# A change to a kernel

A Trainium2 kernel in raw Bass. Each change is traced through the code before it is run; then its result is given, and at the end why.

## The inputs

From the reference program:

~~~python
kernel_name = 'mk_vit_tower_d1_tok_img1024_r4_e6463e'
~~~

The reference program's inputs, by name, type and shape:

~~~text
x: float32 [16, 256, 256, 1]
L0_tok_Wa: float32 [1024, 1]
L0_tok_ba: float32 [1]
L0_tok_Wd1: float32 [3072, 3]
L0_tok_bd1: float32 [3]
L0_tok_Wd2: float32 [12288, 3]
L0_tok_bd2: float32 [3]
L0_tok_Wd3: float32 [49152, 3]
L0_tok_bd3: float32 [3]
L0_attn_Wq: float32 [256, 256]
L0_attn_Wk: float32 [256, 256]
L0_attn_Wv: float32 [256, 256]
L0_attn_Wo: float32 [256, 256]
L0_ffn_wf: float32 [256, 256]
L0_ffn_uf: float32 [256, 256]
L0_ffn_bf: float32 [256]
L0_ffn_wi: float32 [256, 256]
L0_ffn_ui: float32 [256, 256]
L0_ffn_bi: float32 [256]
L0_ffn_wc: float32 [256, 256]
L0_ffn_uc: float32 [256, 256]
L0_ffn_bc: float32 [256]
L0_ffn_wo: float32 [256, 256]
L0_ffn_uo: float32 [256, 256]
L0_ffn_bo: float32 [256]
L0_ffn_in_c: float32 [256]
~~~

## The kernel

This version passes the check below. Parts that the changes do not touch are left out, as marked.

~~~python
from contextlib import ExitStack
import numpy as np
# ... lines 3 to 8 stand in the diff
AX_X = mybir.AxisListType.X
P = 128
IMAGES = 16
S = 256
D = 256
HEADS = 16
DH = D // HEADS
TILES = S // P
KT = D // P
IMG = TILES * D
# ... lines 19 to 23 left out
QK_ROWS = len(Q_BLOCKS) * DH
# ... lines 25 to 28 left out
XW = BR * BC
# ... lines 30 to 33 left out
GROUPS = 4
LOGITS = 3 * GROUPS
# ... lines 36 to 42 stand in the diff
PV_GROUPS = 4
JOBS = ["XT1", "MT", "Q", "K", "WO", "V", "SUM", "XT2", "F", "I", "G", "X"]
JOB_BANK = {"XT1": 0, "MT": 1, "Q": 0, "K": 1, "WO": 0, "V": 1, "SUM": 0, "XT2": 1, "F": 0, "I": 1, "G": 0, "X": 1}
# ... lines 46 to 48 left out
HALF_AT = {"F": 0, "X": 1}
# ... lines 50 to 59 left out
    bank = JOB_BANK[job]
# ... lines 61 to 69 left out
        self.par = t % 2
        looped = k is not None
        self.front = looped or t < IMAGES
        self.middle = looped or 1 <= t <= IMAGES
        self.back = looped or t >= 2
        self.pair = looped or t // 2 + 1 < PAIRS
        self.next_front = looped or t + 1 < IMAGES
    def has(self, job):
        if job == "SUM":
            return self.pair and self.par == 0
        if job == "MT":
            return self.middle
        return self.front if job in FRONT else self.back
    def at(self, count):
        if self.k is None:
            return count(self.t)
        return self.k * (count(self.t + 2) - count(self.t)) + count(self.t)
def wait(eng, sem, slot, count):
    if slot.k is None and count(slot.t) <= 0:
        return
    assert count(slot.t) > 0
    eng.wait_ge(sem, slot.at(count))
def all_slots(eng, body):
    for t in range(FIRST_LOOPED):
        body(Slot(t))
    with eng.Fori(0, LOOPS) as k:
        for s in range(2):
# ... lines 97 to 103 stand in the diff
            return ctx.enter_context(nc.sbuf_tensor(name, shape, dt))
        def ps(name, shape):
# ... lines 106 to 114 stand in the diff
        k_parts = sb("k_parts", [P, 3, 2, S], BF16)
# ... lines 116 to 128 stand in the diff
        neg_max = sb("neg_max", [P, TILES, HEADS])
        neg_max_parts = sb("neg_max_parts", [P, TILES, MAX_PARTS, HEADS], BF16)
        max_rows = sb("max_rows", [MAX_PARTS * HEADS, S], BF16)
# ... lines 132 to 159 left out
        neg_half = sb("neg_half", [P, TILES])
        eps = sb("eps", [P, TILES])
        spare = sb("spare", [P, 1])
        stage = ps("stage", [P, 2, 512])
        s1 = ps("s1", [P, 2, 512])
        s2 = ps("s2", [P, 2, 512])
        pv = ps("pv", [P, 2, 2, S])
        consts_set = sem("consts_set")
        pool_set = sem("pool_set")
        pads_set = sem("pads_set")
        dve_set = sem("dve_set")
        tok_in = sem("tok_in")
        tokw_in = sem("tokw_in")
# ... lines 173 to 178 stand in the diff
        dots_done = sem("dots_done")
        tok_small = sem("tok_small")
# ... lines 181 to 184 left out
        stage_emptied = [sem("stage_emptied0"), sem("stage_emptied1")]
# ... lines 186 to 193 left out
        pv_done, inv_ready, attn_ready = sem("pv_done"), sem("inv_ready"), sem("attn_ready")
# ... lines 195 to 203 left out
        pre_ready, tanh_ready = sem("pre_ready"), sem("tanh_ready")
        out_even, out_odd = sem("out_even"), sem("out_odd")
        stored = sem("stored")
        block = ctx.enter_context(nc.Block())
        def full(eng, slot, job):
            wait(eng, stage_full[JOB_BANK[job]], slot, lambda t: jobs_before(t, job) + 1)
        def emptied(eng, slot, job):
# ... lines 211 to 219 stand in the diff
            src, n = tok_x, XW
            for lv in range(1, LEVELS + 1):
# ... lines 222 to 226 left out
                eng.tensor_tensor(tok_t[:, 0:h], even[:, 0], even[:, 1], ALU.add).then_inc(tok_step, 1)
# ... lines 228 to 230 left out
                dst = tok_c[lv]
# ... lines 232 to 301 left out
        def tok_softmax(eng, slot):
# ... lines 303 to 311 left out
            eng.tensor_tensor(band_w[:, :], tok_exp[:, :], band_s[:, :], ALU.mult).then_inc(tok_small, 1)
        def tok_sum_matmul(eng):
            eng.matmul(bank("SUM")[:, 0:LOGITS], same_image[:, :], dots[:, :], start=True, stop=True)\
               .then_inc(stage_full[JOB_BANK["SUM"]], 1)
        LN = [(bn1, mv1, ln1, xn1), (bn2, mv2, ln2, xn2)]
# ... lines 317 to 323 stand in the diff
            last.then_inc(bn_done[which], 1)
            wait(eng, bn_done[which], slot, LN_COUNT[which])
            eng.memset(spare[:, :], 0.0)
            for i in range(TILES):
                last = eng.bn_aggr(mv[:, i, :], bn[:, i, :])
            last.then_inc(mv_done[which], 1)
        def ln_rstd(eng, slot, which):
            _, mv, ln, _ = LN[which]
            wait(eng, mv_done[which], slot, LN_COUNT[which])
            eng.tensor_tensor(ln[:, 0, :], mv[:, :, 1], eps[:, :], ALU.add).then_inc(eps_done[which], 1)
            wait(eng, eps_done[which], slot, LN_COUNT[which])
            eng.tensor_tensor(ln[:, 1, :], ln[:, 0, :], neg_half[:, :], ALU.pow).then_inc(rstd_done[which], 1)
        def ln_shift(eng, slot, which):
            _, mv, ln, _ = LN[which]
            wait(eng, rstd_done[which], slot, LN_COUNT[which])
            eng.scalar_tensor_tensor(out=ln[:, 2, :], in0=mv[:, :, 0], scalar=-1.0, in1=ln[:, 1, :],
# ... lines 340 to 346 stand in the diff
                                      bias=ln[:, 2, i:i + 1])
            last.then_inc(xn_ready[which], 1)
        BEFORE_FIRST = Slot(-1)
        def store_pair(sp, p_value):
            sp.dma_start(scratch[bass.ds(p_value, 1)].rearrange("o p x -> (o p) x"), tok_x[:, :]).then_inc(rec_out, 16)
        def load_hidden(sp, p_value, first_image):
            pair = scratch[bass.ds(p_value, 1)].rearrange("o (i b ch) (r c) -> (o i) b r ch c", i=2, ch=2, c=BC)
# ... lines 354 to 360 stand in the diff
        HIDDEN_DMAS = 2 * TILES * 2 * 16
        @block.sync
        def _(sp):
            sp.dma_start(tok_x[:, :], x[0]).then_inc(tok_in, 16)
            sp.dma_start(tok_weights[:, :], tok_w).then_inc(tokw_in, 16)
# ... lines 366 to 378 stand in the diff
                    pixels = x[p_value] if slot.k is None else x[bass.ds(p_value, 1)].rearrange("o p x -> (o p) x")
                    sp.dma_start(tok_x[:, :], pixels).then_inc(tok_in, 16)
                if slot.middle:
# ... lines 382 to 384 left out
                if slot.front:
                    for ready, sem_, parts, stack, blocks in ((q3_ready, q_stacked, q_parts, q_stack, Q_BLOCKS),
                                                              (k3_ready, k_stacked, k_parts, k_stack, K_BLOCKS)):
                        wait(sp, ready, slot, lambda t: t + 1)
# ... lines 389 to 407 stand in the diff
            pool.memset(ident[:, :], 0.0).then_inc(pool_set, 1)
# ... lines 409 to 412 left out
            for m in (ident, ident_b):
                pool.affine_select(out=m[:, :], in_=m[:, :], compare_op=ALU.not_equal, fill=1.0, base=0,
                                   pattern=[[-1, P]], channel_multiplier=1).then_inc(consts_set, 1)
            pool.affine_select(out=mask_qk[:, :], in_=mask_qk[:, :], compare_op=ALU.is_ge, fill=MASKED, base=0,
                               pattern=[[-1, P]], channel_multiplier=1).then_inc(consts_set, 1)
# ... lines 418 to 429 stand in the diff
                    wait(pool, tok_in, slot, lambda t: 16 * (t // 2 + 2))
                    tok_forward(pool, slot)
                if slot.pair and slot.par == 1:
                    small_wait(pool, slot, SMALL)
                    tok_backward(pool, slot)
                if slot.back:
                    ln_rstd(pool, slot, 1)
# ... lines 437 to 449 stand in the diff
                for job in JOBS:
# ... lines 451 to 458 stand in the diff
                            act.copy(q_parts[:, 0], bank(job).rearrange("p (m t) -> p m t", m=2)).then_inc(q1_ready, 1)
                        elif job == "K":
                            full(act, slot, job)
                            wait(act, k_stacked, slot, lambda t: 96 * t)
                            act.copy(k_parts[:, 0], bank(job).rearrange("p (m t) -> p m t", m=2)).then_inc(k1_ready, 1)
                            emptied(act, slot, "Q")
# ... lines 465 to 471 stand in the diff
                                last = act.copy(v_pad[:, slot.par, i, :, 0:4:3, :], src[:, i])
                            last.then_inc(stage_emptied[JOB_BANK[job]], 1)
# ... lines 474 to 481 stand in the diff
                            wait(act, c_ready, slot, lambda t: t - 1)
                            for m in range(KT):
                                last = act.activation(gate[:, g, m, :], bank(job)[:, m * S:(m + 1) * S], ACT.Tanh,
                                                      scale=0.5 if job in "FI" else 1.0, bias=gate_b[:, g, m:m + 1])
# ... lines 486 to 492 stand in the diff
                            rows = bank(job)[0:MAX_PARTS * HEADS, :].bitcast(BF16)[:, 0:S]
                            act.copy(max_rows[:, :], rows).then_inc(stage_emptied[JOB_BANK[job]], 1)
                    if job == "WO" and slot.front:
                        emptied(act, slot, "K")
# ... lines 497 to 502 stand in the diff
                        if n % 3 == 0:
                            wait(act, pv_done, slot, lambda t: PV_GROUPS * (t - 1) + n // 3 - 1)
                        wait(act, s2_full, slot, lambda t: S2_BANKS * (t - 1) + n + 1)
                        act.activation(probs[:, n % PROB_RING, :], s2[:, n % 2, :], ACT.Exp, scale=SCALE)\
# ... lines 507 to 527 stand in the diff
            for g, lv in enumerate((3, 3, 2, 1)):
                dve.memset(logit_s[:, 3 * g:3 * g + 3], 0.5 ** lv)
                dve.memset(band_s[:, 3 * g:3 * g + 3], 0.25 ** lv)
            dve.memset(c2[:, :, :], 0.0).then_inc(c_half, 1)
            dve.wait_ge(tok_in, 16)
            tok_forward(dve, FIRST_PAIR)
# ... lines 534 to 540 stand in the diff
            dve.tensor_scalar(gate_b[:, 0:2, :], half_col[:, 0:2, :], 0.5, None, ALU.mult)
            dve.tensor_copy(gate_b[:, 2, :], half_col[:, 2, :]).then_inc(c_ready, 1)
            tok_softmax(dve, FIRST_PAIR)
# ... lines 544 to 550 stand in the diff
            def slot_dve(slot):
                if slot.middle:
# ... lines 553 to 555 left out
                    dve.tensor_tensor(neg_max_parts[:, :, 1, :], neg_max[:, :, :], neg_max_parts[:, :, 0, :],
                                      ALU.subtract).then_inc(max_parts_ready, 1)
                for job in JOBS:
# ... lines 559 to 565 stand in the diff
                        elif job == "Q":
                            wait(dve, q1_ready, slot, lambda t: t + 1)
                            dve.tensor_tensor(q_rest[:, :], bank(job), q_parts[:, 0].rearrange("p m t -> p (m t)"),
                                              ALU.subtract).then_inc(stage_emptied[JOB_BANK[job]], 1)
# ... lines 570 to 579 left out
                        elif job == "G":
# ... lines 581 to 584 left out
                            emptied(dve, slot, "G")
                            dve.scalar_tensor_tensor(out=i, in0=i, scalar=1.0, in1=g, op0=ALU.add, op1=ALU.mult)\
                               .then_inc(c_half, 1)
# ... lines 588 to 593 stand in the diff
                                          k_parts[:, 1].rearrange("p m t -> p (m t)"), ALU.subtract)\
                           .then_inc(k3_ready, 1)
                    if job == "V" and slot.has("SUM"):
# ... lines 597 to 604 left out
                    for n in S1_AT.get(job, ()) if slot.front else ():
                        wait(dve, s1_full, slot, lambda t: S1_BANKS * t + n + 1)
                        if n < 4:
                            src, dst = s1[:, n % 2, :].rearrange("p (h k) -> p h k", h=4), neg_max[:, 0, 4 * n:4 * n + 4]
                        else:
                            src = s1[:, n % 2, :].rearrange("p (h k) -> p h k", h=2)
                            dst = neg_max[:, 1, 2 * (n - 4):2 * (n - 4) + 2]
# ... lines 612 to 621 stand in the diff
            all_slots(dve, slot_dve)
            dve.wait_ge(stage_full[1], jobs_before(SLOTS - 1, "X") + 2)
            dve.tensor_tensor(cu[:, :, :], stage[:, 1, :].rearrange("p (i c) -> p i c", i=TILES),
                              bo_row[:, :].unsqueeze(1).to_broadcast([P, TILES, D]), ALU.add).then_inc(cu_ready, 1)
            dve.wait_ge(cu_ready, 1)
            dve.wait_ge(stage_emptied[1], jobs_before(SLOTS - 1, "X") + 1)
# ... lines 628 to 646 stand in the diff
            pe.wait_ge(dots_done, DOTS)
            tok_sum_matmul(pe)
            def begin(slot, job):
                wait(pe, stage_emptied[JOB_BANK[job]], slot, lambda t: jobs_before(t, job))
            def transposes(job, xn):
                out4 = bank(job).rearrange("p (k t) -> p k t", k=KT)
                for i in range(TILES):
                    for k in range(KT):
# ... lines 655 to 676 stand in the diff
                    wait(pe, attn_ready, slot, lambda t: 2 * (t - 1))
# ... lines 678 to 684 stand in the diff
                    transposes(job, xn1)
                elif job in "QK":
                    begin(slot, job)
# ... lines 688 to 698 stand in the diff
                    tok_sum_matmul(pe)
                elif job == "XT2":
# ... lines 701 to 703 left out
                elif job in "FIG":
                    begin(slot, job)
                    if job == "F":
# ... lines 707 to 716 stand in the diff
                    rows = bank(job)[0:MAX_PARTS * HEADS, :].bitcast(BF16)
                    for i in range(TILES):
                        last = pe.transpose(rows[:, i * P:(i + 1) * P],
                                            neg_max_parts[:, i].rearrange("p a h -> p (a h)"), ident_b[:, :])
                    last.then_inc(stage_full[JOB_BANK[job]], 1)
            def max_scores(slot, n):
# ... lines 723 to 726 left out
                dst = s1[:, n % 2, :]
# ... lines 728 to 732 left out
                for m, h in enumerate(heads):
                    last = pe.matmul(by_head[:, m, :], q_stack[0:QK_ROWS, slot.par, h, i * P:(i + 1) * P],
                                     k_stack[0:QK_ROWS, slot.par, h, 0:keys], start=False, stop=True,
                                     skip_group_check=True)
# ... lines 737 to 739 left out
            def group_heads(g):
                return [8 * (g // 2) + 2 * j + g % 2 for j in range(4)]
            def exp_scores(slot, n):
                g, part = divmod(n, 3)
                par = 1 - slot.par
# ... lines 745 to 751 stand in the diff
                by_head = s2[:, n % 2, :].rearrange("p (h q) -> p h q", q=queries)
                pe.matmul(by_head[:, :, 0:P], ident_b[:, :], mask_kq[:, :].unsqueeze(1).to_broadcast([P, len(heads), P]),
                          start=True, stop=False, skip_group_check=True)
                for m, h in enumerate(heads):
                    last = pe.matmul(by_head[:, m, :], k_stack[0:S2_ROWS, par, place(h), i * P:(i + 1) * P],
                                     q_stack[0:S2_ROWS, par, place(h), S - queries:S], start=False, stop=True,
                                     skip_group_check=True)
                last.then_inc(s2_full, 1)
            def times_v(slot, g):
                half, which = divmod(g, 2)
                par = 1 - slot.par
# ... lines 763 to 781 stand in the diff
                    if slot.has(job):
# ... lines 783 to 787 left out
                    if slot.middle and job in PV_AT:
                        times_v(slot, PV_AT[job])
# ... lines 790 to 804 stand in the diff
    for lv, name in ((1, "Wd3"), (2, "Wd2"), (3, "Wd1")):
        rows, cols = (S >> lv) // 32, (D >> lv) // 2
# ... lines 807 to 809 left out
    tok_w = np.concatenate(parts, axis=1)
    tok_w = np.concatenate([tok_w, tok_w], axis=0)
# ... lines 812 to 819 stand in the diff
    from concourse.bass_utils import run_bass_kernel_spmd
    nc = bacc.Bacc("TRN2", target_bir_lowering=False, num_devices=1)
    arrays = _lay_out(inputs)
# ... lines 823 to 828 stand in the diff
~~~

## The check

Each version is built for the chip and then run in the instruction-level simulator with its race detector on. The run must end, and the outputs must be finite and agree with the reference within bounds. A version can fail by a data race, a semaphore race, a deadlock, NaN or inf, wrong values, a read of memory that it has not written, or a refusal by the build. The simulator fills memory that was never written with NaN and refuses most reads of bytes that still belong to an earlier tile.

## Change 1, to the kernel above

~~~diff
--- before.py
+++ after.py
@@ -3,6 +3,7 @@
 import concourse.bass as bass
 from concourse import mybir
 F32 = mybir.dt.float32
+F32R = mybir.dt.float32r
 BF16 = mybir.dt.bfloat16
 ALU = mybir.AluOpType
 ACT = mybir.ActivationFunctionType
@@ -36,7 +37,9 @@
 W_OFF = {1: 0, 2: 9 * BAND[0], 3: 9 * (BAND[0] + BAND[1])}
 W_A = 9 * sum(BAND)
 W_ALL = W_A + BAND[2]
-WQ, WK, WV, WO, WF, WI, WC, WX, UF, UI, UC, UX = range(12)
+SPLIT = WQ, WK, WV, WF, WI, WC, WX = range(7)
+WHOLE = WO, UF, UI, UC, UX = range(5)
+RING = 8
 S1_BANKS = 12
 S2_BANKS = 12
 PROB_RING = 6
@@ -97,7 +100,7 @@
             body(Slot(FIRST_LOOPED + s, k))
     for t in range(FIRST_LOOPED + 2 * LOOPS, SLOTS):
         body(Slot(t))
-def build(nc, x, weights, tok_w, tok_b, col_b, bo, out, scratch):
+def build(nc, x, weights, tok_w, tok_b, col_b, bo, halves, out, scratch, spill):
     ctx = ExitStack()
     with ctx:
         def sb(name, shape, dt=F32):
@@ -106,9 +109,12 @@
             return ctx.enter_context(nc.psum_tensor(name, shape, F32))
         def sem(name):
             return ctx.enter_context(nc.semaphore(name))
-        hidden = sb("hidden", [P, IMAGES * IMG])
+        hidden = sb("hidden", [P, RING * IMG])
         xo = sb("xo", [P, IMAGES * IMG])
-        w_all = sb("w_all", [P, 12, KT, D])
+        w_hi = sb("w_hi", [P, len(SPLIT), KT, D], F32R)
+        w_lo = sb("w_lo", [P, len(SPLIT), KT, D], F32R)
+        w_all = sb("w_all", [P, len(WHOLE), KT, D])
+        w_raw = xo[:, RING * IMG:(RING + len(SPLIT)) * IMG].rearrange("p (w k c) -> p w k c", w=len(SPLIT), k=KT)
         q_stack = sb("q_stack", [P, 2, HEADS, S], BF16)
         k_stack = sb("k_stack", [P, 2, HEADS, S], BF16)
         q_parts = sb("q_parts", [P, 3, 2, S], BF16)
@@ -116,13 +122,18 @@
         q_rest = sb("q_rest", [P, 2 * S])
         k_rest = sb("k_rest", [P, 2 * S])
         v_pad = sb("v_pad", [P, 2, TILES, HEADS // 2, 4, DH])
-        ones_pad = sb("ones_pad", [P, 2, 2 * DH])
         xn1 = sb("xn1", [P, TILES, D])
         xn2 = sb("xn2", [P, TILES, D])
-        xt1 = sb("xt1", [P, KT, S])
-        xt2 = sb("xt2", [P, KT, S])
+        xt1 = [sb("xt1_hi", [P, KT, S], F32R), sb("xt1_lo", [P, KT, S], F32R)]
+        xt2 = [sb("xt2_hi", [P, KT, S], F32R), sb("xt2_lo", [P, KT, S], F32R)]
         probs = sb("probs", [P, PROB_RING, 512])
-        row_inv = sb("row_inv", [P, 2, S])
+        first_v = sb("first_v", [P, S])
+        second_sum = sb("second_sum", [P, S])
+        pair_v = sb("pair_v", [P, S])
+        row_sum = sb("row_sum", [P, S])
+        row_inv = sb("row_inv", [P, S])
+        side = sb("side", [P, 2])
+        low16, high16 = side[:, 0:1], side[:, 1:2]
         attn_t = sb("attn_t", [P, 2, S])
         gate = sb("gate", [P, 3, 2, S])
         c2 = sb("c2", [P, KT, S])
@@ -173,6 +184,12 @@
         small_in = sem("small_in")
         qkv_in = sem("qkv_in")
         rest_in = sem("rest_in")
+        ffn_in = sem("ffn_in")
+        w_hi_ready, w_lo_ready = sem("w_hi_ready"), sem("w_lo_ready")
+        xt_hi_ready = [sem("xt1_hi_ready"), sem("xt2_hi_ready")]
+        parts_ready, pair_ready, sum_ready, turned_ready = (sem(n) for n in ("parts_ready", "pair_ready", "sum_ready",
+                                                                             "turned_ready"))
+        spilled, reloaded = sem("spilled"), sem("reloaded")
         x_in = tok_in
         u_scaled = sem("u_scaled")
         tok_step = sem("tok_step")
@@ -211,9 +228,8 @@
             wait(eng, stage_emptied[JOB_BANK[job]], slot, lambda t: jobs_before(t, job) + 1)
         def bank(job):
             return stage[:, JOB_BANK[job], :]
-        def image(buf, slot, back):
-            return buf[:, bass.ds(slot.at(lambda t: (t - back) * IMG), IMG)] if slot.k is not None else \
-                buf[:, (slot.t - back) * IMG:(slot.t - back + 1) * IMG]
+        def residual(slot, back):
+            return hidden[:, bass.ds(slot.at(lambda t: t - back) % RING * IMG, IMG)]
         def tok_wait(eng, slot, n):
             wait(eng, tok_step, slot, lambda t: TOK_STEPS * (t // 2 + 1) + n)
         def tok_forward(eng, slot):
@@ -317,7 +333,7 @@
         LN_COUNT = [lambda t: t + 2, lambda t: t - 1]
         def ln_stats(eng, slot, which):
             bn, mv, _, _ = LN[which]
-            src = image(hidden, slot, -1 if which == 0 else 2).rearrange("p (i c) -> p i c", i=TILES)
+            src = residual(slot, -1 if which == 0 else 2).rearrange("p (i c) -> p i c", i=TILES)
             eng.memset(spare[:, :], 0.0)
             for i in range(TILES):
                 last = eng.bn_stats(bn[:, i, :], src[:, i, :])
@@ -340,7 +356,7 @@
                                      op0=ALU.mult, op1=ALU.mult).then_inc(shift_done[which], 1)
         def ln_apply(eng, slot, which):
             _, _, ln, xn = LN[which]
-            src = image(hidden, slot, -1 if which == 0 else 2).rearrange("p (i c) -> p i c", i=TILES)
+            src = residual(slot, -1 if which == 0 else 2).rearrange("p (i c) -> p i c", i=TILES)
             wait(eng, shift_done[which], slot, LN_COUNT[which])
             for i in range(TILES):
                 last = eng.activation(xn[:, i, :], src[:, i, :], ACT.Identity, scale=ln[:, 1, i:i + 1],
@@ -354,7 +370,7 @@
             for i in range(2):
                 for tile in range(TILES):
                     blocks = P // BR
-                    off = (first_image + i) * IMG + tile * D
+                    off = (first_image % RING + i) * IMG + tile * D
                     for ch in range(2):
                         sp.dma_start(hidden[:, bass.ds(off + ch * BC, BC)],
                                      pair[i, tile * blocks:(tile + 1) * blocks, :, ch, :]).then_inc(hidden_in, 16)
@@ -366,13 +382,15 @@
             sp.dma_start(logit_b[:, 0:1], tok_b[0:1].partition_broadcast(P)).then_inc(small_in, 16)
             sp.dma_start(logit_b[:, 3:LOGITS], tok_b[1:10].partition_broadcast(P)).then_inc(small_in, 16)
             sp.dma_start(half_col[:, :, :], col_b).then_inc(small_in, 16)
+            sp.dma_start(side[:, :], halves).then_inc(small_in, 16)
             sp.dma_start(bo_row[:, :], bo.partition_broadcast(P)).then_inc(small_in, 16)
-            sp.dma_start(w_all[:, WQ:WO, :, :], weights[:, WQ:WO]).then_inc(qkv_in, 16)
+            sp.dma_start(w_raw[:, WQ:WF], weights[:, WQ:WF]).then_inc(qkv_in, 16)
+            sp.dma_start(w_raw[:, WF:], weights[:, WF:len(SPLIT)]).then_inc(ffn_in, 16)
             sp.wait_ge(tok_step, TOK_STEPS)
             store_pair(sp, 0)
             sp.wait_ge(rec_out, 16)
             load_hidden(sp, 0, 0)
-            sp.dma_start(w_all[:, WO:12, :, :], weights[:, WO:12]).then_inc(rest_in, 16)
+            sp.dma_start(w_all[:, :, :, :], weights[:, len(SPLIT):]).then_inc(rest_in, 16)
             def slot_dmas(slot):
                 if slot.pair and slot.par == 0:
                     p_value = slot.at(lambda t: t // 2 + 1)
@@ -389,19 +407,32 @@
                         for b, part in enumerate(blocks):
                             sp.dma_start(stack[DH * b:DH * (b + 1), slot.par].rearrange("r h t -> r (h t)"),
                                          parts[:, part].rearrange("p m t -> p (m t)")).then_inc(sem_, 16)
+                if slot.back and (slot.k is not None or slot.t - 2 < RING):
+                    emptied(sp, slot, "WO")
+                    sp.dma_start(spill[bass.ds(slot.at(lambda t: t - 2), 1)].rearrange("o p x -> (o p) x"),
+                                 residual(slot, 2)).then_inc(spilled, 16)
                 if slot.pair and slot.par == 1:
+                    if slot.k is not None:
+                        wait(sp, spilled, slot, lambda t: 16 * (t - 2))
                     tok_wait(sp, slot, TOK_STEPS)
                     p_value = slot.at(lambda t: t // 2 + 1)
                     store_pair(sp, p_value)
                     wait(sp, rec_out, slot, lambda t: 16 * (t // 2 + 2))
                     load_hidden(sp, p_value, slot.at(lambda t: t + 1))
             all_slots(sp, slot_dmas)
-            with sp.Fori(0, IMAGES // 2) as k:
+            def store_image(k, s, ready):
+                sp.wait_ge(ready, k + 1)
+                sp.dma_start(out[bass.ds((2 * k + s + RING) % IMAGES, 1)].rearrange("o (i p) c -> p (o i) c", p=P),
+                             xo[:, bass.ds((2 * k + s + RING) % IMAGES * IMG, IMG)].rearrange("p (i c) -> p i c", i=TILES))\
+                  .then_inc(stored, 16)
+            with sp.Fori(0, RING // 2) as k:
                 for s, ready in ((0, out_even), (1, out_odd)):
-                    sp.wait_ge(ready, k + 1)
-                    sp.dma_start(out[bass.ds(2 * k + s, 1)].rearrange("o (i p) c -> p (o i) c", p=P),
-                                 xo[:, bass.ds((2 * k + s) * IMG, IMG)].rearrange("p (i c) -> p i c", i=TILES))\
-                      .then_inc(stored, 16)
+                    store_image(k, s, ready)
+                    sp.dma_start(hidden[:, bass.ds((2 * k + s) * IMG, IMG)],
+                                 spill[bass.ds(2 * k + s, 1)].rearrange("o p x -> (o p) x")).then_inc(reloaded, 16)
+            with sp.Fori(RING // 2, IMAGES // 2) as k:
+                for s, ready in ((0, out_even), (1, out_odd)):
+                    store_image(k, s, ready)
             sp.wait_ge(stored, 16 * IMAGES)
         @block.gpsimd
         def _(pool):
@@ -418,12 +449,17 @@
             pool.affine_select(out=mask_kq[:, :], in_=mask_kq[:, :], compare_op=ALU.is_ge, fill=MASKED, base=0,
                                pattern=[[1, P]], channel_multiplier=-1).then_inc(consts_set, 1)
             for par in range(2):
-                pool.memset(v_pad[:, par], 0.0).then_inc(pads_set, 1)
+                pool.memset(v_pad[:, par], 1.0).then_inc(pads_set, 1)
             pool.wait_ge(consts_set, 7)
-            pool.wait_ge(pads_set, 4)
+            pool.wait_ge(pads_set, 2)
             for par in range(2):
                 pool.memset(k_stack[QK_ROWS:S2_ROWS, par, :, :], 1.0).then_inc(pads_set, 1)
-            pool.wait_ge(pads_set, 6)
+            pool.wait_ge(pads_set, 4)
+            for first, end, arrived in ((WQ, WF, qkv_in), (WF, len(SPLIT), ffn_in)):
+                pool.wait_ge(arrived, 16)
+                for w in range(first, end):
+                    pool.wait_ge(w_hi_ready, w + 1)
+                    pool.tensor_tensor(w_lo[:, w], w_raw[:, w], w_hi[:, w], ALU.subtract).then_inc(w_lo_ready, 1)
             ln_rstd(pool, BEFORE_FIRST, 0)
             def slot_pool(slot):
                 if slot.pair and slot.par == 0:
@@ -437,13 +473,23 @@
                 if slot.next_front:
                     ln_rstd(pool, slot, 0)
             all_slots(pool, slot_pool)
-            with pool.Fori(0, IMAGES // 2) as k:
-                at = 2 * k * IMG
+            def finish_even(k):
+                xo_at = bass.ds((2 * k + RING) % IMAGES * IMG, IMG)
+                pool.tensor_tensor(xo[:, xo_at], xo[:, xo_at], hidden[:, bass.ds(2 * k % RING * IMG, IMG)], ALU.add)\
+                    .then_inc(out_even, 1)
+            with pool.Fori(0, RING // 2) as k:
                 pool.wait_ge(tanh_ready, 2 * k + 1)
-                pool.tensor_tensor(xo[:, bass.ds(at, IMG)], xo[:, bass.ds(at, IMG)], hidden[:, bass.ds(at, IMG)],
-                                   ALU.add).then_inc(out_even, 1)
+                finish_even(k)
+            with pool.Fori(RING // 2, IMAGES // 2) as k:
+                pool.wait_ge(reloaded, 32 * k + 16 - 16 * RING)
+                pool.wait_ge(tanh_ready, 2 * k + 1)
+                finish_even(k)
         @block.scalar
         def _(act):
+            for first, end, arrived in ((WQ, WF, qkv_in), (WF, len(SPLIT), ffn_in)):
+                act.wait_ge(arrived, 16)
+                for w in range(first, end):
+                    act.copy(w_hi[:, w], w_raw[:, w]).then_inc(w_hi_ready, 1)
             tok_exps(act, FIRST_PAIR)
             ln_apply(act, BEFORE_FIRST, 0)
             def slot_act(slot):
@@ -451,8 +497,8 @@
                     if slot.has(job):
                         if job == "XT1":
                             full(act, slot, job)
-                            act.copy(xt1[:, :, :], bank(job).rearrange("p (k t) -> p k t", k=KT))\
-                               .then_inc(stage_emptied[JOB_BANK[job]], 1)
+                            act.copy(xt1[0][:, :, :], bank(job).rearrange("p (k t) -> p k t", k=KT))\
+                               .then_inc(xt_hi_ready[0], 1)
                         elif job == "Q":
                             full(act, slot, job)
                             wait(act, q_stacked, slot, lambda t: 96 * t)
@@ -465,7 +511,7 @@
                             act.copy(q_parts[:, 1], q_rest[:, :].rearrange("p (m t) -> p m t", m=2)).then_inc(q2_ready, 1)
                         elif job == "V":
                             if slot.k is None and slot.t == 0:
-                                act.wait_ge(pads_set, 6)
+                                act.wait_ge(pads_set, 4)
                             full(act, slot, job)
                             src = bank(job).rearrange("p (i g s r) -> p i g s r", i=TILES, s=2, r=DH)
                             for i in range(TILES):
@@ -474,8 +520,8 @@
                         elif job == "XT2":
                             ln_apply(act, slot, 1)
                             full(act, slot, job)
-                            act.copy(xt2[:, :, :], bank(job).rearrange("p (k t) -> p k t", k=KT))\
-                               .then_inc(stage_emptied[JOB_BANK[job]], 1)
+                            act.copy(xt2[0][:, :, :], bank(job).rearrange("p (k t) -> p k t", k=KT))\
+                               .then_inc(xt_hi_ready[1], 1)
                         elif job in "FIG":
                             g = "FIG".index(job)
                             full(act, slot, job)
@@ -486,7 +532,7 @@
                             last.then_inc(stage_emptied[JOB_BANK[job]], 1)
                         elif job == "X":
                             full(act, slot, job)
-                            act.copy(image(xo, slot, 2), bank(job)).then_inc(stage_emptied[JOB_BANK[job]], 1)
+                            act.copy(xo[:, bass.ds(slot.at(lambda t: (t - 2) * IMG), IMG)], bank(job)).then_inc(stage_emptied[JOB_BANK[job]], 1)
                         elif job == "MT":
                             full(act, slot, job)
                             wait(act, max_stacked, slot, lambda t: 16 * (t - 1))
@@ -497,6 +543,13 @@
                         act.copy(k_parts[:, 1], k_rest[:, :].rearrange("p (m t) -> p m t", m=2)).then_inc(k2_ready, 1)
                     if job == "XT2" and slot.has("SUM"):
                         tok_exps(act, slot)
+                    if slot.middle and job in HALF_AT:
+                        half = HALF_AT[job]
+                        wait(act, pv_done, slot, lambda t: PV_GROUPS * (t - 1) + 2 * half + 2)
+                        wait(act, attn_ready, slot, lambda t: 2 * (t - 1) + half)
+                        act.activation(first_v[:, :], pv[:, half, 0], ACT.Copy, scale=low16)
+                        act.activation(second_sum[:, :], pv[:, half, 1], ACT.Copy, scale=low16)\
+                           .then_inc(parts_ready, 1)
                     if job == "G" and slot.next_front:
                         ln_apply(act, slot, 0)
                     for n in S2_AT.get(job, ()) if slot.middle else ():
@@ -507,21 +560,18 @@
                            .then_inc(probs_ready, 1)
             all_slots(act, slot_act)
             with act.Fori(0, IMAGES) as k:
+                at = bass.ds((k + RING) % IMAGES * IMG, IMG)
                 act.wait_ge(pre_ready, k + 1)
-                act.activation(xo[:, bass.ds(k * IMG, IMG)], xo[:, bass.ds(k * IMG, IMG)], ACT.Tanh)\
-                   .then_inc(tanh_ready, 1)
+                act.activation(xo[:, at], xo[:, at], ACT.Tanh).then_inc(tanh_ready, 1)
         @block.vector
         def _(dve):
             dve.memset(same_image[:, :], 0.0)
             dve.memset(eps[:, :], EPS)
-            dve.memset(neg_half[:, :], -0.5)
-            dve.memset(ones_pad[:, :, :], 0.0).then_inc(dve_set, 1)
+            dve.memset(spare[:, :], 0.0).then_inc(dve_set, 1)
             dve.wait_ge(dve_set, 1)
-            dve.memset(ones_pad[:, 0, 0:DH], 1.0)
-            dve.memset(ones_pad[:, 1, DH:2 * DH], 1.0).then_inc(pads_set, 2)
             for i in range(2):
                 dve.memset(same_image[64 * i:64 * (i + 1), 64 * i:64 * (i + 1)], 1.0).then_inc(consts_set, 1)
-            dve.memset(spare[:, :], 0.0).then_inc(consts_set, 1)
+            dve.memset(neg_half[:, :], -0.5).then_inc(consts_set, 1)
             dve.memset(dots[:, 0:3], 0.0)
             dve.memset(logit_b[:, 1:2], 0.0)
             dve.memset(logit_b[:, 2:3], MASKED)
@@ -534,7 +584,7 @@
             dve.wait_ge(tokw_in, 16)
             dve.wait_ge(c_half, 1)
             tok_dots(dve, FIRST_PAIR)
-            dve.wait_ge(small_in, 64)
+            dve.wait_ge(small_in, 80)
             tok_logits(dve, FIRST_PAIR)
             for m in range(KT):
                 dve.tensor_scalar(c2[:, m, :], c2[:, m, :], half_col[:, 3, m:m + 1], 2.0, ALU.add, ALU.mult)
@@ -544,7 +594,7 @@
             small_wait(dve, FIRST_PAIR, SMALL)
             tok_backward(dve, FIRST_PAIR)
             dve.wait_ge(rest_in, 16)
-            dve.tensor_scalar(w_all[:, UF:12, :, :], w_all[:, UF:12, :, :], 0.5, None, ALU.mult).then_inc(u_scaled, 1)
+            dve.tensor_scalar(w_all[:, UF:, :, :], w_all[:, UF:, :, :], 0.5, None, ALU.mult).then_inc(u_scaled, 1)
             dve.wait_ge(hidden_in, HIDDEN_DMAS)
             ln_stats(dve, BEFORE_FIRST, 0)
             ln_shift(dve, BEFORE_FIRST, 0)
@@ -559,7 +609,7 @@
                     if slot.has(job):
                         if job == "WO":
                             full(dve, slot, job)
-                            h = image(hidden, slot, 2)
+                            h = residual(slot, 2)
                             dve.tensor_tensor(h, h, bank(job), ALU.add).then_inc(stage_emptied[JOB_BANK[job]], 1)
                             emptied(dve, slot, job)
                             ln_stats(dve, slot, 1)
@@ -588,6 +638,12 @@
                             wait(dve, c_half, slot, lambda t: t)
                             dve.scalar_tensor_tensor(out=c, in0=f, scalar=0.5, in1=i, op0=ALU.mult, op1=ALU.add)\
                                .then_inc(c_ready, 1)
+                    if job in ("XT1", "XT2") and slot.has(job):
+                        n = int(job[2]) - 1
+                        xt = (xt1, xt2)[n]
+                        wait(dve, xt_hi_ready[n], slot, lambda t: t + 1 - 2 * n)
+                        dve.tensor_tensor(xt[1][:, :, :], bank(job).rearrange("p (k t) -> p k t", k=KT), xt[0][:, :, :],
+                                          ALU.subtract).then_inc(stage_emptied[JOB_BANK[job]], 1)
                     if job == "WO" and slot.front:
                         wait(dve, k2_ready, slot, lambda t: t + 1)
                         dve.tensor_tensor(k_parts[:, 2].rearrange("p m t -> p (m t)"), k_rest[:, :],
@@ -612,10 +668,20 @@
                         dve.tensor_reduce(dst, src, AX_X, ALU.max, negate=True).then_inc(s1_emptied, 1)
                     if slot.middle and job in HALF_AT:
                         half = HALF_AT[job]
-                        wait(dve, pv_done, slot, lambda t: PV_GROUPS * (t - 1) + 2 * half + 2)
-                        dve.reciprocal(row_inv[:, half], pv[:, half, 1]).then_inc(inv_ready, 1)
-                        wait(dve, inv_ready, slot, lambda t: 2 * (t - 1) + half + 1)
-                        dve.tensor_tensor(attn_t[:, half], pv[:, half, 0], row_inv[:, half], ALU.mult)\
+                        here = lambda t: 2 * (t - 1) + half + 1
+                        wait(dve, parts_ready, slot, here)
+                        dve.scalar_tensor_tensor(out=row_sum[:, :], in0=pv[:, half, 0], scalar=high16,
+                                                 in1=second_sum[:, :], op0=ALU.mult, op1=ALU.add).then_inc(sum_ready, 1)
+                        dve.scalar_tensor_tensor(out=pair_v[:, :], in0=pv[:, half, 1], scalar=high16,
+                                                 in1=first_v[:, :], op0=ALU.mult, op1=ALU.add).then_inc(pair_ready, 1)
+                        wait(dve, sum_ready, slot, here)
+                        dve.memset(spare[:, :], 0.0)
+                        dve.stream_shuffle(row_inv[:, :], row_sum[:, :], [*range(DH, 2 * DH), *range(DH)])\
+                           .then_inc(turned_ready, 1)
+                        wait(dve, turned_ready, slot, here)
+                        dve.reciprocal(row_inv[:, :], row_inv[:, :]).then_inc(inv_ready, 1)
+                        wait(dve, inv_ready, slot, here)
+                        dve.tensor_tensor(attn_t[:, half], pair_v[:, :], row_inv[:, :], ALU.mult)\
                            .then_inc(attn_ready, 1)
                     if job == "G" and slot.next_front:
                         ln_shift(dve, slot, 0)
@@ -628,19 +694,26 @@
             flat_cu = cu[:, :, :].rearrange("p i c -> p (i c)")
             def pre(at):
                 dve.tensor_tensor(xo[:, at], xo[:, at], flat_cu, ALU.add).then_inc(pre_ready, 1)
-            pre(slice(0, IMG))
-            pre(slice(IMG, 2 * IMG))
+            def place_of(j):
+                return bass.ds((j + RING) % IMAGES * IMG, IMG)
             def finish_odd(k):
-                at = bass.ds((2 * k + 1) * IMG, IMG)
+                at = place_of(2 * k + 1)
                 dve.wait_ge(tanh_ready, 2 * k + 2)
-                dve.tensor_tensor(xo[:, at], xo[:, at], hidden[:, at], ALU.add).then_inc(out_odd, 1)
-            with dve.Fori(0, IMAGES // 2 - 1) as k:
-                pre(bass.ds((2 * k + 2) * IMG, IMG))
-                pre(bass.ds((2 * k + 3) * IMG, IMG))
+                dve.tensor_tensor(xo[:, at], xo[:, at], hidden[:, bass.ds((2 * k + 1) % RING * IMG, IMG)], ALU.add)\
+                   .then_inc(out_odd, 1)
+            pre(place_of(0))
+            pre(place_of(1))
+            with dve.Fori(0, RING // 2) as k:
+                pre(place_of(2 * k + 2))
+                pre(place_of(2 * k + 3))
                 finish_odd(k)
-            last = slice((IMAGES - 1) * IMG, IMAGES * IMG)
-            dve.wait_ge(tanh_ready, IMAGES)
-            dve.tensor_tensor(xo[:, last], xo[:, last], hidden[:, last], ALU.add).then_inc(out_odd, 1)
+            with dve.Fori(RING // 2, IMAGES // 2 - 1) as k:
+                pre(place_of(2 * k + 2))
+                pre(place_of(2 * k + 3))
+                dve.wait_ge(reloaded, 32 * k + 32 - 16 * RING)
+                finish_odd(k)
+            dve.wait_ge(reloaded, 16 * RING)
+            finish_odd(IMAGES // 2 - 1)
         @block.tensor
         def _(pe):
             pe.wait_ge(consts_set, 7)
@@ -655,22 +728,28 @@
                         last = pe.transpose(out4[:, k, i * P:(i + 1) * P], xn[:, i, k * P:(k + 1) * P], ident[:, :])
                 last.then_inc(stage_full[JOB_BANK[job]], 1)
             def product(dst, terms):
-                n = len(terms) * KT
-                for a, (lhs, rhs) in enumerate(terms):
-                    for k in range(KT):
-                        last = pe.matmul(dst, lhs(k), rhs(k), start=(a == 0 and k == 0), stop=(a * KT + k == n - 1))
+                for n, (lhs, rhs) in enumerate(terms):
+                    last = pe.matmul(dst, lhs, rhs, start=(n == 0), stop=(n == len(terms) - 1))
                 return last
-            def by_feature(job, *pairs):
+            def split_terms(a, b, cols_a, cols_b):
+                return [(a[i][:, k, cols_a], b[j][:, k, cols_b]) for k in range(KT) for i, j in ((0, 0), (1, 0), (0, 1))]
+            def split_weight(w):
+                return w_hi[:, w], w_lo[:, w]
+            EVERY = slice(0, S)
+            def by_feature(job, w, xt, u=None):
                 for m in range(2):
                     cols = slice(m * P, (m + 1) * P)
-                    last = product(bank(job)[:, m * S:(m + 1) * S],
-                                   [(lambda k, w=w, c=cols: w_all[:, w, k, c], lambda k, b=b: b[:, k, :]) for w, b in pairs])
+                    terms = split_terms(split_weight(w), xt, cols, EVERY)
+                    if u is not None:
+                        terms += [(w_all[:, u, k, cols], c2[:, k, :]) for k in range(KT)]
+                    last = product(bank(job)[:, m * S:(m + 1) * S], terms)
                 last.then_inc(stage_full[JOB_BANK[job]], 1)
-            def by_token(b, w, xt):
+            def by_token(b, terms):
                 for i in range(TILES):
-                    last = product(stage[:, b, i * D:(i + 1) * D],
-                                   [(lambda k, i=i: xt[:, k, i * P:(i + 1) * P], lambda k: w_all[:, w, k, :])])
+                    last = product(stage[:, b, i * D:(i + 1) * D], terms(slice(i * P, (i + 1) * P)))
                 last.then_inc(stage_full[b], 1)
+            def whole_terms(xt, w):
+                return lambda toks: [(xt[:, k, toks], w_all[:, w, k, :]) for k in range(KT)]
             def job_matmuls(slot, job):
                 if job == "WO":
                     begin(slot, job)
@@ -678,7 +757,7 @@
                     if slot.k is not None and slot.par == 0:
                         pe.wait_ge(rest_in, 16)
                         pe.wait_ge(u_scaled, 1)
-                    by_token(JOB_BANK[job], WO, attn_t)
+                    by_token(JOB_BANK[job], whole_terms(attn_t, WO))
                 elif job == "XT1":
                     begin(slot, job)
                     wait(pe, xn_ready[0], slot, lambda t: t + 1)
@@ -688,11 +767,11 @@
                     if job == "Q":
                         emptied(pe, slot, "XT1")
                     if slot.k is None and slot.t == 0:
-                        pe.wait_ge(qkv_in, 16)
-                    by_feature(job, (WQ if job == "Q" else WK, xt1))
+                        pe.wait_ge(w_lo_ready, len(SPLIT))
+                    by_feature(job, WQ if job == "Q" else WK, xt1)
                 elif job == "V":
                     begin(slot, job)
-                    by_token(JOB_BANK[job], WV, xt1)
+                    by_token(JOB_BANK[job], lambda toks: split_terms(xt1, split_weight(WV), toks, EVERY))
                 elif job == "SUM":
                     begin(slot, job)
                     wait(pe, dots_done, slot, lambda t: DOTS * (t // 2 + 2))
@@ -707,10 +786,10 @@
                         emptied(pe, slot, "XT2")
                         wait(pe, c_ready, slot, lambda t: t - 1)
                     g = "FIG".index(job)
-                    by_feature(job, (WF + g, xt2), (UF + g, c2))
+                    by_feature(job, WF + g, xt2, UF + g)
                 elif job == "X":
                     begin(slot, job)
-                    by_token(JOB_BANK[job], WX, xt2)
+                    by_token(JOB_BANK[job], lambda toks: split_terms(xt2, split_weight(WX), toks, EVERY))
                 elif job == "MT":
                     begin(slot, job)
                     wait(pe, max_parts_ready, slot, lambda t: t)
@@ -745,7 +824,7 @@
                 if n == 0:
                     wait(pe, max_stacked, slot, lambda t: 16 * t)
                     if slot.k is None:
-                        pe.wait_ge(pads_set, 6)
+                        pe.wait_ge(pads_set, 4)
                 wait(pe, probs_ready, slot, lambda t: S2_BANKS * (t - 1) + n - 1)
                 heads = group_heads(g)[2 * part:2 * part + 2] if part < 2 else group_heads(g)
                 i, queries = (0, S) if part < 2 else (1, P)
@@ -763,19 +842,15 @@
                 wait(pe, probs_ready, slot, lambda t: S2_BANKS * (t - 1) + 3 * (g + 1))
                 if which == 0:
                     wait(pe, attn_ready, slot, lambda t: 2 * (t - 1) - 1 + half)
-                for values in (True, False):
-                    for i, queries in ((0, S), (1, P)):
-                        for j, h in enumerate(group_heads(g)):
-                            b = (3 * g + (j // 2 if i == 0 else 2)) % PROB_RING
-                            m = j % 2 if i == 0 else j
-                            if values:
-                                lhs = v_pad[:, par, i, h // 2, 2 * which:2 * which + 2, :].rearrange("p a r -> p (a r)")
-                            else:
-                                lhs = ones_pad[:, which, :]
-                            last = pe.matmul(pv[32 * j:32 * (j + 1), half, 0 if values else 1, S - queries:S], lhs,
-                                             probs[:, b, m * queries:(m + 1) * queries],
-                                             start=(values and which == 0 and i == 0), stop=(which == 1 and i == 1),
-                                             skip_group_check=True)
+                for i, queries in ((0, S), (1, P)):
+                    for j, h in enumerate(group_heads(g)):
+                        b = (3 * g + (j // 2 if i == 0 else 2)) % PROB_RING
+                        m = j % 2 if i == 0 else j
+                        lhs = v_pad[:, par, i, h // 2, 2 * which:2 * which + 2, :].rearrange("p a r -> p (a r)")
+                        last = pe.matmul(pv[32 * j:32 * (j + 1), half, which, S - queries:S], lhs,
+                                         probs[:, b, m * queries:(m + 1) * queries],
+                                         start=(which == 0 and i == 0), stop=(which == 1 and i == 1),
+                                         skip_group_check=True)
                 last.then_inc(pv_done, 1)
             def slot_pe(slot):
                 for job in JOBS:
@@ -790,15 +865,16 @@
             all_slots(pe, slot_pe)
             pe.wait_ge(stage_emptied[1], jobs_before(SLOTS - 1, "X") + 1)
             pe.wait_ge(c_ready, IMAGES + 1)
-            by_token(1, UX, c2)
+            by_token(1, whole_terms(c2, UX))
 def _lay_out(inputs):
     a = {k: np.asarray(v) for k, v in inputs.items()}
     def tiles(w):
         return w.reshape(KT, P, D).transpose(1, 0, 2)
     def by_row_of_head(w):
         return w.reshape(D, 2, HEADS // 2, DH).transpose(0, 1, 3, 2).reshape(D, D)
-    mats = [by_row_of_head(a["L0_attn_Wq"].T), by_row_of_head(a["L0_attn_Wk"].T), a["L0_attn_Wv"].T, a["L0_attn_Wo"].T]
-    mats += [a["L0_ffn_" + n].T for n in ("wf", "wi", "wc", "wo", "uf", "ui", "uc", "uo")]
+    mats = [by_row_of_head(a["L0_attn_Wq"].T), by_row_of_head(a["L0_attn_Wk"].T), a["L0_attn_Wv"].T]
+    mats += [a["L0_ffn_" + n].T for n in ("wf", "wi", "wc", "wo")] + [a["L0_attn_Wo"].T]
+    mats += [a["L0_ffn_" + n].T for n in ("uf", "ui", "uc", "uo")]
     weights = np.stack([tiles(m) for m in mats], axis=1)
     vhd = [1, 0, 2]
     parts = []
@@ -812,8 +888,10 @@
     tok_b = np.concatenate([a["L0_tok_ba"]] + [a["L0_tok_" + n][vhd] for n in ("bd1", "bd2", "bd3")])
     x = a["x"].reshape(PAIRS, 2, S // BR, BR, 2, BC).transpose(0, 1, 2, 4, 3, 5).reshape(PAIRS, P, XW)
     col_b = np.stack([a["L0_ffn_" + n].reshape(KT, P).T for n in ("bf", "bi", "bc", "in_c")], axis=1)
+    high = (np.arange(P) // DH % 2).astype(np.float32)
+    halves = np.stack([1 - high, high], axis=1)
     arrays = {"x_in": x, "weights_in": weights, "tok_w_in": tok_w, "tok_b_in": tok_b, "col_b_in": col_b,
-              "bo_in": a["L0_ffn_bo"]}
+              "bo_in": a["L0_ffn_bo"], "halves_in": halves}
     return {k: np.ascontiguousarray(v) for k, v in arrays.items()}
 def kernel(**inputs):
     import concourse.bacc as bacc
@@ -823,6 +901,7 @@
     args = [nc.dram_tensor(k, v.shape, mybir.dt.from_np(v.dtype), kind="ExternalInput").ap() for k, v in arrays.items()]
     out = nc.dram_tensor("out", (IMAGES, S, D), F32, kind="ExternalOutput").ap()
     scratch = nc.dram_tensor("scratch", (PAIRS, P, XW), F32, kind="Internal").ap()
-    build(nc, *args, out, scratch)
+    spill = nc.dram_tensor("spill", (IMAGES, P, IMG), F32, kind="Internal").ap()
+    build(nc, *args, out, scratch, spill)
     result = run_bass_kernel_spmd(nc, [arrays], core_ids=[0])
     return result.results[0]["out"]
~~~

### Trace

1. The diff in order.
- F32R is added. Weights split into seven SPLIT and five WHOLE matrices. RING = 8.
- `build` gains `halves` and `spill`.
- `hidden` shrinks to 8 images. `w_hi`, `w_lo` are new; `w_raw` aliases `xo` images 8 to 14. `ones_pad` goes. `xt1`/`xt2` become hi/lo pairs. `first_v`, `second_sum`, `pair_v`, `row_sum`, `side` appear.
- New semaphores include `ffn_in`, `w_hi_ready`, `w_lo_ready`, `xt_hi_ready`, `parts_ready`, `spilled`, `reloaded`.
- `image` becomes `residual`, modulo 8.
- SP loads weights in three parts, spills, waits, and reloads at the end.
- Pool fills `v_pad` with 1.0, `pads_set` totals 4, and Pool computes `w_lo`; its tail splits.
- ACT makes `w_hi`, the hi copies and the two masked `pv` copies; its tail rotates.
- DVE makes the lo parts, the new normaliser and a rotated tail.
- PE uses three-term products and one value-and-ones matmul.
- The host reorders the matrices and adds `halves`.

2. Weight indices. The host order is Wq, Wk, Wv, wf, wi, wc, wo, then Wo, uf, ui, uc, uo. SPLIT gives WF..WX = 3..6; WHOLE gives WO = 0, UF..UX = 1..4. `WF + g` with `UF + g` pairs wf/uf, wi/ui, wc/uc. `w_all[:, UF:]` scales the last four. Consistent.

3. Does an `xo` write hit `w_raw` while it is read? Image 8 is written in slot 10. PE waits `w_lo_ready` for 7 before the first Q, and Pool increments it after each read of `w_raw` and `w_hi`. ACT's own reads come before. The chain through Q closes it.

4. Constants. `pads_set`: two `v_pad` memsets, then two on `k_stack`, 4 in all; every printed wait asks 4. `consts_set` exchanges the `spare` memset for the `neg_half` memset, so 7 remains. `small_in`: two logit DMAs, `half_col`, `side`, `bo_row`, giving 80, which `dve.wait_ge(small_in, 80)` asks. ACT reads `side` after `tok_exps`, whose waits are left out.

5. Transposed halves. ACT copies hi and increments `xt_hi_ready`; DVE waits t+1 for XT1 and t-1 for XT2 (slot 2 gives 1), subtracts, and increments `stage_emptied`. One increment per bank job remains. PE's `emptied(pe, slot, "XT1")` covers both halves. The next slot's copies follow `stage_full` of transposes issued after V or X; the Trainium skill's TensorE page states that matmuls start and complete in program order. Closed.

6. Normaliser. which 0 uses [V, ones], which 1 uses [ones, V]. In a quadrant, `pv[...,0]` is values low, sums high; `pv[...,1]` is the reverse. `row_sum` low holds the second sum, high the first; the shuffle by 16 swaps them. `pair_v` holds first values low, second high. They match. One start on which 0, i 0 clears the bank for each quadrant; which 1 then overwrites on clear bits. `pair_ready` is never waited on; does the product read a stale `pair_v`? The shuffle follows `pair_v` on the FIFO DVE and `turned_ready` is waited on, so the read stands behind it.

7. ACT and DVE on one `pv` bank: DVE waits `parts_ready`, set by ACT's second copy. PE's next write to that half waits `attn_ready`, after both DVE reads. `first_v` is rewritten only after `attn_ready >= 2(t-1)+half`. Could ACT's new `pv_done` wait in X precede an exponential that PE needs? `S2_AT` and `PV_AT` are left out, so nothing is concluded there.

8. Space: hidden -16,384; weights 38,912 - 24,576 = +14,336; xt +4,096; `ones_pad` -256; `row_inv` -1,024; four new maps +4,096; side +8. Growth is 4,872 bytes per partition; the total cannot be formed from the printed lines.

9. Tail indices. j = 0 gives image 8, residual slot 0; j = 8 gives image 0, slot 0 reloaded. Pool at k = 4 waits 128 + 16 - 128 = 16; DVE at k = 4 waits 32; the last waits 128. SP reloads slot j only after `out_even` or `out_odd` says it was consumed. Counts agree in total.

10. Does the `spilled` wait identify its DMAs? In slot t SP issues the spill of image t-2, so t-1 are issued by then. If t is odd and looped it executes
`wait(sp, spilled, slot, lambda t: 16 * (t - 2))`
and then loads into the ring. A looped slot 7 has spills 0 to 5 issued, 96 increments possible, and waits for 80. The loads replace images 0 and 1. The count is one DMA short of what is in flight, so five full completions out of six, or a mixture, meet it. The Trainium skill's DMA page says completion is not FIFO per issuing engine and that two DMAs in flight sharing one semaphore can satisfy a partial count early. Is there another wait between spills? `emptied(sp, slot, "WO")` orders only DVE against the spill, not one spill's completion against another. Each earlier wait, at odd slots, likewise leaves one short. In slot 5 the wait is 48 of 64. So no full count is ever demanded.

11. The same question for `reloaded`. SP issues reload 0 after `out_even` 1 and reload 1 after `out_odd` 1 without waiting on `reloaded`. Pool at k = 4 waits 16 while up to eight reloads can be in flight on that semaphore; reload 1's increments can help meet it. DVE's 32 has the same form until the last, 128, which is a full count. By contrast `small_in` and `stored` ask for the full issued total, and `qkv_in`/`ffn_in` are kept apart.

12. Weighing. Arithmetic, masks, bank reuse and aliasing close. Two new DMA semaphores are waited on at partial counts with other increments outstanding, at every looped odd slot. The forecast is a semaphore race, first at `spilled`, then at `reloaded`. The remaining doubt is whether one queue's DMAs are taken as ordered, and the unseen placement in step 7.

Verdict before the run: it fails with a semaphore race (chance of passing: 38 in 100).

### Result

The version failed with a semaphore race.

~~~text
SemaphoreRace: SP (I-4369) waits for semaphore $118 spilled >= 16, which can be met by SP (I-168) (incremented it to 16) and also by SP (I-206) (incremented it to 32): on hardware the wait may pass after either.
~~~

## Trying a fix

Step 10 names it: in slot 3 SP's wait for `spilled` asks 16, while I-168 and I-206 raise it to 16 and 32. The repair must count all t - 1 issued spills. Step 11's `reloaded` has the same slip: SP must drain each reload before the next.

~~~diff
--- before.py
+++ after.py
@@ -414,5 +414,5 @@
                 if slot.pair and slot.par == 1:
                     if slot.k is not None:
-                        wait(sp, spilled, slot, lambda t: 16 * (t - 2))
+                        wait(sp, spilled, slot, lambda t: 16 * (t - 1))
                     tok_wait(sp, slot, TOK_STEPS)
                     p_value = slot.at(lambda t: t // 2 + 1)
@@ -431,4 +431,5 @@
                     sp.dma_start(hidden[:, bass.ds((2 * k + s) * IMG, IMG)],
                                  spill[bass.ds(2 * k + s, 1)].rearrange("o p x -> (o p) x")).then_inc(reloaded, 16)
+                    sp.wait_ge(reloaded, 32 * k + 16 * s + 16)
             with sp.Fori(RING // 2, IMAGES // 2) as k:
                 for s, ready in ((0, out_even), (1, out_odd)):
~~~

Slot 3 now asks 32, slot 5 asks 64, and each later spill is issued after such a full wait. SP's tail wait orders reload n + 1 behind reload n, so Pool's 16, 48 and DVE's 32, 64 each name a fixed set. SP waits only for DMAs already issued, so no cycle is added. The risk left is a second fault hidden so far, such as the unseen placement of ACT's `pv_done` waits. Chance of passing: 80 in 100.

The patched version passed the check.

The run confirms that the two edits together pass the check; it does not prove the `reloaded` edit alone, and the patched version was not run on a chip. The patch cures both partial counts. It gives up overlap between reloads, and between a reload and the next store. SP now also waits for the spill just issued before `store_pair`. Two sentences of the try are too strong, "The repair must count all t - 1 issued spills" and "SP must drain each reload before the next": a semaphore per DMA in flight would also do in both places.

## Why change 1 failed

The message and the Trainium skill's DMA page give the rule: a partial count cannot tell two DMAs in flight apart. Before the change each image kept its own place in `hidden`, so nothing was spilled.

Chip harm at `spilled` is doubtful: reuse starts at slot 7, where the full `rec_out` wait, on a store issued after those spills, likely covers them. At `reloaded` the page makes a stale read a real hazard.

The trace in hindsight. Step 10 decided it: it found the partial count, and its 80 of 96 and 48 of 64 recount correctly, though the first case is slot 3.

Step 12 is false in "at every looped odd slot" for both semaphores: only `spilled` is waited on there, while `reloaded` is waited on in the tails of Pool and DVE.

Step 10 omits the full `rec_out` wait before `load_hidden`, which bears on chip harm. Step 11's second fault was named by no message; the patched version closes it with SP's wait after each reload, which no run tested alone.

Step 4 is false in "every printed wait asks 4": the diff also prints `pool.wait_ge(pads_set, 2)`, which asks the full count of the two `v_pad` memsets issued by then, so no fault follows from it. Steps 4 and 7 left doubts on unprinted lines (`tok_exps`, `S2_AT`, `PV_AT`); the patched version's pass settles them for the check.

To carry over. When a change adds a DMA semaphore with repeated increments, compare each wait's count with everything that may have been issued on it by then. A wait below that total is safe only when each increment it does not count is ordered after the wait or after the increments that it counts, for example by a full wait before the next DMA is issued. Otherwise wait for that total, or give each DMA in flight its own semaphore.
